# A change to a kernel

A Trainium2 kernel in raw Bass. Each change is traced through the code before it is run; then its result is given, and at the end why.

## The kernel

This version passes the check below. Parts that the changes do not touch are left out, as marked.

~~~python
import concourse.bass as bass
from concourse import mybir
from contextlib import ExitStack
# ... lines 4 to 9 stand in the diff
P = 128
def build(nc, x, ctxT, ctx, w_cq, w_c, w_q, b3, wlT, b_l, wr, br, w1, b1, w2, b2, out):
    N, D = x.shape
    Q = ctx.shape[0]
    E, _, F = w1.shape
    T = N // P
    QT = -(-Q // P)
    QF = Q // P
    QTAIL = Q - QF * P
    QP = QT * P
    FC = F // P
    CH = 512
    NCH = -(-Q // CH)
    GR = 2 * CH
    NG = -(-Q // GR)
    TW = GR // P
    TAILP = QP - (NG - 1) * GR
# ... lines 27 to 32 stand in the diff
    def tiles(e):
        return range(e * TW, min((e + 1) * TW, QT))
    es = ExitStack()
    with es:
        def sb(name, shape, dt=F32):
# ... lines 38 to 51 stand in the diff
        S = sb("S", [P, Q])
        Pf = sb("Pf", [P, 3, GR])
        Phl = sb("Phl", [P, 3, 2, GR], F16)
# ... lines 55 to 60 stand in the diff
        st = sb("st", [P, T, 6])
        rstd = sb("rstd", [P, T])
        sc1 = sb("sc1", [P, T])
        sc2 = sb("sc2", [P, T])
        mxp = sb("mxp", [P, NG])
        mx = sb("mx", [P, T])
        negb = sb("negb", [P, T])
# ... lines 68 to 70 left out
        otmp = sb("otmp", [P, D])
# ... lines 72 to 75 left out
        wl = sb("wl", [P, 4, D])
        blr = sb("blr", [1, D])
        Mrow = sb("Mrow", [P, T])
        m1 = sb("m1", [P, 1])
        m2 = sb("m2", [1, 1])
        nM = sb("nM", [P, 1])
        eb = sb("eb", [P, T])
        es1 = sb("es1", [P, 1])
        Bi = sb("Bi", [P, 1])
        q2c = sb("q2c", [P, 1])
# ... lines 86 to 104 stand in the diff
        psO = es.enter_context(nc.psum_tensor("psO", [P, CH], F32))
# ... lines 106 to 111 stand in the diff
        qtail_landed = sem("qtail_landed")
        late_landed = sem("late_landed")
        w1_landed = sem("w1_landed")
        w2_landed = sem("w2_landed")
        out_landed = sem("out_landed")
        consts_ready = sem("consts_ready")
        tail_zeroed = sem("tail_zeroed")
# ... lines 119 to 123 left out
        qTh_ready = sem("qTh_ready")
        qTl_ready = sem("qTl_ready")
# ... lines 126 to 134 left out
        high_done = sem("high_done")
        low_done = sem("low_done")
        low_pool_done = sem("low_pool_done")
        pv_done = sem("pv_done")
        o_small = sem("o_small")
        o_out = sem("o_out")
        post_pe = sem("post_pe")
# ... lines 142 to 152 stand in the diff
            j0, j1 = n * 8, min(n * 8 + 8, QT)
            return stageN[:, j0 * D:j1 * D].rearrange("p (j d) -> p j d", d=D), j0, j1
        LOW_POOL = (3,)
        LOW_DVE = [e for e in range(NG) if e not in LOW_POOL]
        def wait_low(eng, t, e):
            if e in LOW_POOL:
                eng.wait_ge(low_pool_done, t * len(LOW_POOL) + LOW_POOL.index(e) + 1)
            else:
                eng.wait_ge(low_done, t * len(LOW_DVE) + LOW_DVE.index(e) + 1)
        def piece(e):
            n, w = len(tiles(e)), cols(e, GR)[1] - e * GR
            buf = Phl[:, e % 3, :, :] if e < NG - 1 else Ptail[:, :, :]
            return (buf.rearrange("p a w -> p (a w)"), buf[:, 0, 0:w], buf[:, 1, 0:w],
                    PT[:, 2 * e * TW:2 * e * TW + 2 * n, :])
        @block.sync
        def _(sp):
            sp.dma_start(x_sb[:, :, :], x.rearrange("(t p) d -> p t d", p=P)).then_inc(x_landed, 16)
            for n in range(NG):
                a, b = cols(n, GR)
                sp.dma_start(stageT[:, a:b], ctxT[:, a:b]).then_inc(qT_landed[n], 16)
            for n in range(NG):
                j0, j1 = n * 8, min(n * 8 + 8, QF)
                sp.dma_start(stageN[:, j0 * D:j1 * D].rearrange("p (j d) -> p j d", d=D),
                             ctx[j0 * P:j1 * P, :].rearrange("(j p) d -> p j d", p=P)).then_inc(qn_landed[n], 16)
# ... lines 177 to 188 stand in the diff
                    sp.wait_ge(pv_done, (t - 1) * NG + e + 1)
                else:
                    sp.wait_ge(qn_ready, e + 1)
                src, _, _, dst = piece(e)
                sp.dma_start_transpose(dst, src).then_inc(pT_landed[e], 16)
# ... lines 194 to 204 stand in the diff
            nc.gpsimd.memset(ones[:, :], 1.0).then_inc(consts_ready, 1)
            pool.wait_ge(consts_ready, 2)
            nc.gpsimd.affine_select(out=idf[:, :], in_=idf[:, :], compare_op=ALU.not_equal, fill=1.0, base=0,
# ... lines 208 to 215 stand in the diff
                nc.gpsimd.tensor_tensor(qTl[:, a:b], stageT[:, a:b], qTh[:, a:b],
                                        ALU.subtract).then_inc(qTl_pool_ready, 1)
            for n in range(NG):
                pool.wait_ge(qnh_ready, n + 1)
# ... lines 220 to 231 stand in the diff
                act.dma_start(vecs[:, i:i + 1], v.rearrange("(p o) -> p o", o=1)).then_inc(small_landed, 16)
            act.dma_start(b3s[:, :], b3.rearrange("(p o) -> p o", o=1)).then_inc(small_landed, 16)
# ... lines 234 to 241 stand in the diff
                a, b = cols(n, GR)
                act.wait_ge(qT_landed[n], 16)
                nc.scalar.copy(qTh[:, a:b], stageT[:, a:b]).then_inc(qTh_ready, 1)
            for n in range(NG):
                act.wait_ge(qn_landed[n], 16)
                if n == NG - 1:
                    act.wait_ge(qtail_landed, 16)
                src, j0, j1 = ctx_rows(n)
                nc.scalar.copy(qn[:, j0:j1, 0, :], src).then_inc(qnh_ready, 1)
            def exp_piece(t, e):
# ... lines 252 to 256 left out
                elif not isinstance(t, int):
                    wait_low(act, t - 1, (NG - 1, 4, 5)[e])
                nc.scalar.activation(Pf[:, e % 3, 0:b - a], S[:, a:b], ACT.Exp, bias=negb[:, bass.ds(t, 1)],
                                     accum_out=Lp[:, bass.ds(t * NG + e, 1)]).then_inc(exp_done, 1)
            def high(t, e, has_prev):
                act.wait_ge(exp_done, t * NG + e + 1)
                if e == NG - 1 and has_prev:
# ... lines 264 to 269 stand in the diff
                    act.wait_ge(pT_landed[e + 3], 16 * t)
                _, hi, _, _ = piece(e)
                nc.scalar.copy(hi, Pf[:, e % 3, 0:hi.shape[1]]).then_inc(high_done, 1)
            def step(t, has_prev):
                for e in range(NG):
                    exp_piece(t, e)
                    high(t, e, has_prev)
            step(0, False)
            with act.Fori(1, T) as t:
                step(t, True)
            act.wait_ge(post_dve, 3)
            nc.scalar.activation(eb[:, :], Mrow[:, :], ACT.Exp, bias=nM[:, :],
# ... lines 282 to 296 stand in the diff
            def link(ins):
                chain[0] += 1
                ins.then_inc(dve_chain, 1)
                dve.wait_ge(dve_chain, chain[0])
            def layernorm(src, dst, done, sqrt_sem, sqrt_at, ready_sem):
                for t in range(T):
                    last = nc.vector.bn_stats(out=st[:, t, :], in_=src[:, t, :])
                link(last)
                for t in range(T):
                    last = nc.vector.bn_aggr(out=mv[:, t, :], in_=st[:, t, :])
                link(last)
                nc.vector.tensor_scalar(sc2[:, :], mv[:, :, 1], EPS, None, ALU.add).then_inc(ready_sem, 1)
                dve.wait_ge(sqrt_sem, sqrt_at)
                link(nc.vector.reciprocal(rstd[:, :], sc1[:, :]))
                link(nc.vector.tensor_tensor(sc1[:, :], rstd[:, :], rstd[:, :], ALU.mult))
                link(nc.vector.tensor_tensor(sc1[:, :], sc1[:, :], sc2[:, :], ALU.mult))
                link(nc.vector.tensor_scalar(sc1[:, :], sc1[:, :], -0.5, 1.5, ALU.mult, ALU.add))
                link(nc.vector.tensor_tensor(rstd[:, :], rstd[:, :], sc1[:, :], ALU.mult))
                for t in range(T):
                    nc.vector.tensor_scalar(dst[:, t, :], src[:, t, :], mv[:, t, 0:1], rstd[:, t:t + 1],
                                            ALU.subtract, ALU.mult).then_inc(done, 1)
            dve.wait_ge(x_landed, 16)
            layernorm(x_sb, c_sb, c_ready, sqrt_ready, 1, var_ready)
            dve.wait_ge(small_landed, 16 * NSMALL)
            link(nc.vector.tensor_scalar(vecs16[:, :], vecs[:, 0:2], GS, None, ALU.mult))
            nc.vector.tensor_copy(b3r[:, :], b3s[:, :].broadcast_to([3, T])).then_inc(g_ready, 1)
            for h in range(2):
                a, b = h * CH, (h + 1) * CH
                dve.wait_ge(cT_in_psum, h + 1)
                nc.vector.tensor_copy(cT[:, a:b], psT[h][:, :])
                link(nc.vector.tensor_scalar(g32[:, a:b], psT[h][:, :], vecs16[:, 0:1], vecs16[:, 1:2],
                                             ALU.mult, ALU.add))
                link(nc.vector.tensor_copy(gh[:, a:b], g32[:, a:b]))
                nc.vector.tensor_tensor(gl[:, a:b], g32[:, a:b], gh[:, a:b], ALU.subtract).then_inc(g_ready, 1)
            def low_qT(n):
                a, b = cols(n, GR)
                dve.wait_ge(qTh_ready, n + 1)
                nc.vector.tensor_tensor(qTl[:, a:b], stageT[:, a:b], qTh[:, a:b],
                                        ALU.subtract).then_inc(qTl_ready, 1)
            def scores(u, n, has_prev):
                a, b = cols(n, GR)
                dve.wait_ge(scores_in_psum, u * NG + n + 1)
                if has_prev:
# ... lines 340 to 342 left out
                nc.vector.tensor_scalar(out=S[:, a:b], in0=psS[n % 3][:, 0:b - a], scalar1=1.0 / GS, scalar2=None,
                                        op0=ALU.mult, op1=ALU.max,
                                        accum_out=mxp[:, n:n + 1]).then_inc(scores_out, 1)
            def row_max(u):
                dve.wait_ge(scores_out, (u + 1) * NG)
                nc.vector.tensor_reduce(out=mx[:, bass.ds(u, 1)], in_=mxp[:, :], axis=AX.X,
                                        op=ALU.max).then_inc(max_parts, 1)
                dve.wait_ge(max_parts, u + 1)
                nc.vector.tensor_scalar(negb[:, bass.ds(u, 1)], mx[:, bass.ds(u, 1)], -1.0, LIFT,
                                        ALU.mult, ALU.add).then_inc(negb_ready, 1)
            def low(t, e):
# ... lines 354 to 357 left out
                nc.vector.tensor_tensor(lo, Pf[:, e % 3, 0:hi.shape[1]], hi, ALU.subtract).then_inc(low_done, 1)
            def attended(t, odd):
                nc.vector.tensor_reduce(out=Ls[:, :], in_=Lp[:, bass.ds(t * NG, NG)], axis=AX.X,
                                        op=ALU.add).then_inc(o_small, 1)
# ... lines 362 to 365 left out
                nc.vector.tensor_scalar(otmp[:, :], psA[odd][:, 0:D], Li[:, :], None, ALU.mult).then_inc(o_small, 1)
                dve.wait_ge(o_small, 3 * t + 3)
                nc.vector.scalar_tensor_tensor(out=a_sb[:, bass.ts(t, D)], in0=psA[odd][:, D:2 * D], scalar=Li[:, :],
                                               in1=otmp[:, :], op0=ALU.mult, op1=ALU.add).then_inc(o_out, 1)
            def step(t, odd, has_prev, has_next):
                for e in range(NG):
                    if e == LAG and has_prev:
# ... lines 373 to 385 left out
            step(0, 0, False, True)
            with dve.Fori(1, T - 2, 2) as t:
                step(t, 1, True, True)
                step(t + 1, 0, True, True)
            step(T - 1, 1, True, False)
            attended(T - 1, 1)
            dve.wait_ge(post_pe, 1)
            link(nc.vector.tensor_tensor(Mrow[:, :], mx[:, :], psS[0][:, 0:T], ALU.add))
            nc.vector.tensor_reduce(out=m1[:, :], in_=Mrow[:, :], axis=AX.X, op=ALU.max).then_inc(post_dve, 1)
            dve.wait_ge(post_pe, 2)
            nc.vector.tensor_reduce(out=m2[:, :], in_=psS[1][0:1, 0:P], axis=AX.X, op=ALU.max).then_inc(post_dve, 1)
            dve.wait_ge(post_pe, 3)
            nc.vector.tensor_scalar(nM[:, :], psS[0][:, CH:CH + 1], -1.0, None, ALU.mult).then_inc(post_dve, 1)
            dve.wait_ge(post_pe, 4)
            link(nc.vector.reciprocal(Bi[:, :], psS[1][:, CH:CH + 1]))
            link(nc.vector.tensor_tensor(q2c[:, :], psO[:, 0:1], Bi[:, :], ALU.mult))
            dve.wait_ge(late_landed, 16 * NLATE)
            nc.vector.scalar_tensor_tensor(out=wc2[:, :], in0=wl[:, 3, :], scalar=q2c[:, :], in1=wl[:, 0, :],
                                           op0=ALU.mult, op1=ALU.add).then_inc(post_dve, 1)
            for h in range(2):
                a, b = h * CH, (h + 1) * CH
# ... lines 407 to 417 stand in the diff
                nc.vector.tensor_copy(x2T[:, h * CH:(h + 1) * CH], psT[h][:, :]).then_inc(post_dve, 1)
            dve.wait_ge(post_pe, 11)
            link(nc.vector.tensor_copy(rsc[:, :, :], psO[:, 0:T * E].rearrange("p (t e) -> p t e", e=E)))
# ... lines 421 to 446 stand in the diff
            for t in range(T):
                pe.wait_ge(c_ready, t + 1)
                last = nc.tensor.transpose(psT[t // 4][:, (t % 4) * P:(t % 4 + 1) * P], c_sb[:, t, :], idf[:, :])
                if t % 4 == 3:
                    last.then_inc(cT_in_psum, 1)
            def scores(u, c, has_prev):
                a, b = cols(c, CH)
                n = c // 2
                if c % 2 == 0:
                    if n >= 3:
                        pe.wait_ge(scores_out, u * NG + n - 2)
                    elif has_prev and n == 0:
                        pe.wait_ge(scores_out, u * NG)
                dst = psS[n % 3][:, (c % 2) * CH:(c % 2) * CH + b - a]
                g_h, g_l = gh[:, bass.ts(u, P)], gl[:, bass.ts(u, P)]
                nc.tensor.matmul(dst, g_h, qTh[:, a:b], start=True, stop=False)
                nc.tensor.matmul(dst, g_h, qTl[:, a:b], start=False, stop=False)
                last = nc.tensor.matmul(dst, g_l, qTh[:, a:b], start=False, stop=True)
                if c % 2 == 1 or c == NCH - 1:
                    last.then_inc(scores_in_psum, 1)
            def weighted(t, odd, e, has_prev):
                pe.wait_ge(pT_landed[e], 16 * (t + 1))
                if not has_prev:
                    pe.wait_ge(qn_ready, e + 1)
                if has_prev and e == 0 and (not isinstance(t, int) or t > 1):
                    pe.wait_ge(o_out, t - 1)
                n = len(tiles(e))
                for i, j in enumerate(tiles(e)):
                    nc.tensor.matmul(psA[odd][:, 0:2 * D], PT[:, 2 * e * TW + i, :],
                                     qn[:, j, :, :].rearrange("p a d -> p (a d)"),
                                     start=(j == 0), stop=False, skip_group_check=True)
                    last = nc.tensor.matmul(psA[odd][:, 0:D], PT[:, 2 * e * TW + n + i, :], qn[:, j, 0, :],
                                            start=False, stop=(j == QT - 1), skip_group_check=True)
                last.then_inc(pv_done, 1)
            def step(t, odd, has_prev, has_next):
                for e in range(NG):
# ... lines 483 to 485 left out
                    if e >= LAG:
                        weighted(t, odd, e - LAG, has_prev)
                    elif has_prev:
                        weighted(t - 1, 1 - odd, NG - LAG + e, True)
            pe.wait_ge(g_ready, 3)
            for c in range(NCH):
                if c % 2 == 0 and c // 2 in DVE_LOW:
                    pe.wait_ge(qTl_ready, DVE_LOW.index(c // 2) + 1)
                elif c % 2 == 0:
                    pe.wait_ge(qTl_pool_ready, POOL_LOW.index(c // 2) + 1)
                scores(0, c, False)
            step(0, 0, False, True)
            pe.wait_ge(qn_ready, NG)
            with pe.Fori(1, T - 2, 2) as t:
                step(t, 1, True, True)
                step(t + 1, 0, True, True)
            step(T - 1, 1, True, False)
# ... lines 503 to 505 left out
            nc.tensor.matmul(psS[0][:, 0:T], ones[0:3, :], b3r[:, :], start=True, stop=False, skip_group_check=True)
            for t in range(T):
                last = nc.tensor.matmul(psS[0][:, t:t + 1], cT[:, t * P:(t + 1) * P], vecs[:, 2:3],
                                        start=False, stop=(t == T - 1), skip_group_check=True)
            last.then_inc(post_pe, 1)
            pe.wait_ge(post_dve, 1)
            nc.tensor.transpose(psS[1][0:1, 0:P], m1[:, :], idf[:, :]).then_inc(post_pe, 1)
            pe.wait_ge(post_dve, 2)
            nc.tensor.matmul(psS[0][:, CH:CH + 1], ones[0:1, :], m2[:, :], start=True, stop=True).then_inc(post_pe, 1)
            pe.wait_ge(post_act, 1)
            pe.wait_ge(o_out, T)
            for t in range(T):
                nc.tensor.matmul(psO[:, 0:1], c_sb[:, t, :], eb[:, t:t + 1], start=(t == 0), stop=(t == T - 1))
            nc.tensor.matmul(psS[1][:, CH:CH + 1], ones[:, :], es1[:, :], start=True, stop=True).then_inc(post_pe, 1)
            for t in range(T):
                last = nc.tensor.transpose(psT[t // 4][:, (t % 4) * P:(t % 4 + 1) * P], a_sb[:, t * D:(t + 1) * D],
                                           idf[:, :])
                if t % 4 == 3:
                    last.then_inc(post_pe, 1)
            for h in range(2):
                pe.wait_ge(post_dve, 4 + h + 1)
                for j in range(4):
                    t = 4 * h + j
                    dst = psS[h][:, j * D:(j + 1) * D]
                    r = slice(t * P, (t + 1) * P)
                    nc.tensor.matmul(dst, ones[0:1, :], blr[:, :], start=True, stop=False)
                    nc.tensor.matmul(dst, cT[:, r], wc2[:, :], start=False, stop=False)
                    nc.tensor.matmul(dst, aT[:, r], wl[:, 1, :], start=False, stop=False)
                    last = nc.tensor.matmul(dst, caT[:, r], wl[:, 2, :], start=False, stop=True)
                last.then_inc(post_pe, 1)
            base = 7
            for t in range(T):
                pe.wait_ge(post_dve, base + t + 1)
                last = nc.tensor.transpose(psT[t // 4][:, (t % 4) * P:(t % 4 + 1) * P], x2n[:, t, :], idf[:, :])
                if t % 4 == 3:
                    last.then_inc(post_pe, 1)
            pe.wait_ge(post_dve, base + T + 2)
            for t in range(T):
                dst = psO[:, t * E:(t + 1) * E]
# ... lines 545 to 576 stand in the diff
    from concourse import mybir as _mybir
    from concourse.bass_utils import run_bass_kernel_spmd as _run
    a = {k: _np.asarray(v) for k, v in inputs.items()}
    arrays = {
        "in_x": a["x"][0],
        "in_ctxT": a["ctx_1024"][0].T,
        "in_ctx": a["ctx_1024"][0],
        "in_w_cq": a["L0_xattn_w_cq"],
        "in_w_c": a["L0_xattn_w_c"],
        "in_w_q": a["L0_xattn_w_q"],
        "in_b3": _np.stack([a["L0_xattn_b_cq"], a["L0_xattn_b_c"], a["L0_xattn_b_q"]]),
        "in_wlT": a["L0_xattn_W_l"].T,
        "in_b_l": a["L0_xattn_b_l"],
# ... lines 590 to 596 stand in the diff
    arrays = {k: _np.ascontiguousarray(v) for k, v in arrays.items()}
    nc = _bacc.Bacc("TRN2", target_bir_lowering=False, num_devices=1)
    args = [nc.dram_tensor(k, v.shape, _mybir.dt.from_np(v.dtype), kind="ExternalInput").ap()
            for k, v in arrays.items()]
    args.append(nc.dram_tensor("out_x", arrays["in_x"].shape, _mybir.dt.float32, kind="ExternalOutput").ap())
    build(nc, *args)
    r = _run(nc, [arrays], core_ids=[0])
    return r.results[0]["out_x"][None]
~~~

## The check

Each version is built for the chip and then run in the instruction-level simulator with its race detector on. The run must end, and the outputs must be finite and agree with the reference within bounds. A version can fail by a data race, a semaphore race, a deadlock, NaN or inf, wrong values, a read of memory that it has not written, or a refusal by the build. The simulator fills memory that was never written with NaN and refuses most reads of bytes that still belong to an earlier tile.

## Change 1, to the kernel above

~~~diff
--- before.py
+++ after.py
@@ -4,6 +4,7 @@
 import math
 F32 = mybir.dt.float32
 F16 = mybir.dt.float16
+I32 = mybir.dt.int32
 ACT = mybir.ActivationFunctionType
 ALU = mybir.AluOpType
 AX = mybir.AxisListType
@@ -27,6 +28,12 @@
     GS = 16.0
     LIFT = 14 * math.log(2.0)
     EPS = 1e-5
+    NB = T + E - 1
+    ROUTE_CONSTS = 17
+    ROW = 2 * D + 1
+    NOWHERE = 1 << 20
+    RING = 3
+    XRE = E * F + (F + D) + (F + D) // 2
     LAG = 4
     def cols(k, size):
         return k * size, min((k + 1) * size, Q)
@@ -38,14 +45,13 @@
             return es.enter_context(nc.sbuf_tensor(name, shape, dt))
         def sem(name):
             return es.enter_context(nc.semaphore(name))
-        x_sb = sb("x_sb", [P, T, D])
         c_sb = sb("c_sb", [P, T, D])
         cT = sb("cT", [P, N])
-        g32 = sb("g32", [P, N])
         gh = sb("gh", [P, N], F16)
         gl = sb("gl", [P, N], F16)
         stageT = sb("stageT", [P, Q])
-        w2f = sb("w2f", [P, E * FC * D])
+        w1p = sb("w1p", [P, 2, E * F], F16)
+        w2p = sb("w2p", [P, 2, E * F], F16)
         qTh = sb("qTh", [P, Q], F16)
         qTl = sb("qTl", [P, Q], F16)
         qn = sb("qn", [P, QT, 2, D], F16)
@@ -55,6 +61,7 @@
         Ptail = sb("Ptail", [P, 2, TAILP], F16)
         PT = sb("PT", [P, 2 * QT, P], F16)
         a_sb = sb("a_sb", [P, N])
+        g32 = a_sb
         idf = sb("idf", [P, P])
         ones = sb("ones", [P, P])
         mv = sb("mv", [P, T, 2])
@@ -86,19 +93,50 @@
         wc2 = sb("wc2", [P, D])
         wrs = sb("wrs", [P, E])
         brs = sb("brs", [1, E])
-        rsc = sb("rsc", [P, T, E])
-        rmx = sb("rmx", [P, T])
+        stageN = PT[:, :, :].rearrange("p j c -> p (j c)").bitcast(F32)
+        x_re = stageT[:, XRE:XRE + N].rearrange("p (t d) -> p t d", d=D)
+        b12 = stageT[:, XRE + N:XRE + N + (F + D) // 2].bitcast(F16)
+        pick = stageT[:, E * F:E * F + E * P // 2].bitcast(F16).rearrange("p (e w) -> p e w", w=P)
+        before = sb("before", [P, P], F16)
+        ones16 = sb("ones16", [P, P], F16)
         iota_e = sb("iota_e", [P, E])
-        cand = sb("cand", [P, T, E])
-        oneh = sb("oneh", [P, T, E])
-        b1s = sb("b1s", [P, E, FC])
-        b2s = sb("b2s", [1, E, D])
+        ints = sb("ints", [P, NB * E], I32)
+        kedge = sb("kedge", [P, E, T])
+        slot_no = sb("slot_no", [P, NB, E])
+        tri = sb("tri", [P, E, E])
+        token = sb("token", [P, T], I32)
+        ids = sb("ids", [P, RING], I32)
+        aT, caT = S[:, 0:N], S[:, N:2 * N]
+        at = [0]
+        def carve(n, dt=F32):
+            at[0] += n
+            return S[:, at[0] - n:at[0]].bitcast(dt) if dt != F32 else S[:, at[0] - n:at[0]]
+        xblk = carve(RING * D).rearrange("p (r d) -> p r d", d=D)
+        rest = carve(NB * (D + 1)).rearrange("p (b w) -> p b w", w=D + 1)
+        hf = carve(RING * F).rearrange("p (r f) -> p r f", f=F)
+        more = carve(E * T).rearrange("p (a b) -> p a b", b=T)
+        rank = carve(T * E).rearrange("p (a b) -> p a b", b=E)
+        rsc = carve(T * E).rearrange("p (a b) -> p a b", b=E)
+        cand = carve(T * E).rearrange("p (a b) -> p a b", b=E)
+        past = carve(NB * E).rearrange("p (a b) -> p a b", b=E)
+        oneh = carve(T * E // 2, F16).rearrange("p (a b) -> p a b", b=E)
+        nblk, sblk, eblk = carve(E), carve(E), carve(E)
+        posf, rmx, bexpf = carve(T), carve(T), carve(NB)
+        pos, bexp = carve(T, I32), carve(NB, I32)
+        empty = Phl[:, 2, :, :].rearrange("p a w -> p (a w)").bitcast(F32)[:, 0:ROW]
+        Pc = Phl[:, :, :, :].rearrange("p r a w -> p (r a w)")
+        hp = Pc[:, 0:RING * 2 * F].rearrange("p (r a f) -> p r a f", r=RING, a=2)
+        xTp = Pc[:, RING * 2 * F:RING * 2 * F + RING * 2 * P].rearrange("p (r a w) -> p r a w", r=RING, a=2)
+        pay = Pf[:, :, :].rearrange("p r w -> p (r w)")[:, 0:T * ROW].rearrange("p (t w) -> p t w", w=ROW)
+        x2n = pay[:, :, 0:D]
+        x1 = pay[:, :, D:2 * D]
         stageN = PT[:, :, :].rearrange("p j c -> p (j c)").bitcast(F32)
-        aT, caT = S[:, 0:N], S[:, N:2 * N]
-        hT = S[:, 2 * N:2 * N + 2 * FC * CH].rearrange("p (a f n) -> p a f n", a=2, f=FC)
-        x1 = Pf[:, 0, :].rearrange("p (t d) -> p t d", d=D)
-        x2n = Pf[:, 1, :].rearrange("p (t d) -> p t d", d=D)
-        x2T = Pf[:, 2, :]
+        x2T = stageN[:, 0:N]
+        yf = stageT[:, 0:RING * D].rearrange("p (r d) -> p r d", d=D)
+        yt = stageT[:, RING * D:2 * RING * D].rearrange("p (r d) -> p r d", d=D)
+        x_sb = Pf[:, 0, :].rearrange("p (t d) -> p t d", d=D)
+        b12f = stageT[0:40, E * F:E * F + F + D]
+        b12t = stageT[0:40, E * F + F + D:E * F + F + D + (F + D) // 2].bitcast(F16)
         psS = [es.enter_context(nc.psum_tensor(f"psS{i}", [P, GR], F32)) for i in range(3)]
         psX = es.enter_context(nc.psum_tensor("psX", [P, CH], F32))
         psT = [psS[2][:, 0:CH], psS[2][:, CH:GR], psX]
@@ -106,6 +144,7 @@
         psA = [psO, psX]
         bankS = [psS[0][:, 0:CH], psS[0][:, CH:GR], psS[1][:, 0:CH], psS[1][:, CH:GR]]
         x_landed = sem("x_landed")
+        x_re_landed = sem("x_re_landed")
         small_landed = sem("small_landed")
         qT_landed = [sem(f"qT_landed{n}") for n in range(NG)]
         qn_landed = [sem(f"qn_landed{n}") for n in range(NG)]
@@ -142,11 +181,36 @@
         post_dve = sem("post_dve")
         post_act = sem("post_act")
         dve_chain = sem("dve_chain")
+        route_consts = sem("route_consts")
+        w_high = sem("w_high")
+        w_low = sem("w_low")
+        b12_landed = sem("b12_landed")
+        b12_ready = sem("b12_ready")
+        empty_ready = sem("empty_ready")
+        slots_emptied = sem("slots_emptied")
+        tokens_ready = sem("tokens_ready")
+        route_ready = sem("route_ready")
+        experts_ready = sem("experts_ready")
+        pos_ready = sem("pos_ready")
+        rows_sent = sem("rows_sent")
+        x_blk_landed = [sem(f"x_blk_landed{i}") for i in range(RING)]
+        rest_landed = sem("rest_landed")
+        xT_in_psum = sem("xT_in_psum")
+        xT_high = sem("xT_high")
+        xT_low = sem("xT_low")
         h_in_psum = sem("h_in_psum")
         gelu_done = sem("gelu_done")
+        h_high = sem("h_high")
+        h_low = sem("h_low")
         y_in_psum = sem("y_in_psum")
-        y_added = sem("y_added")
+        y_part = sem("y_part")
+        y_ready = sem("y_ready")
+        y_landed = [sem(f"y_landed{i}") for i in range(RING)]
+        xs = nc.dram_tensor("rows_by_expert", [NB * P, ROW], F32).ap()
         block = es.enter_context(nc.Block())
+        psH = [psS[i][:, 0:CH] for i in range(RING)]
+        psY = [psS[i][:, CH:CH + 2 * D] for i in range(RING)]
+        psXT = [psX, psO, psX]
         POOL_LOW = (3, 5)
         DVE_LOW = [n for n in range(NG) if n not in POOL_LOW]
         def ctx_rows(n):
@@ -177,12 +241,17 @@
             sp.wait_ge(tail_zeroed, 1)
             sp.dma_start(stageN[0:QTAIL, QF * D:QT * D], ctx[QF * P:Q, :]).then_inc(qtail_landed, 16)
             sp.dma_start(wl[:, :, :], wlT.rearrange("(k p) o -> p k o", p=P)).then_inc(late_landed, 16)
+            sp.wait_ge(empty_ready, 2)
+            sp.dma_start(xs.rearrange("(k p) w -> p k w", p=P),
+                         empty[:, :].unsqueeze(1).broadcast_to([P, NB, ROW])).then_inc(slots_emptied, 16)
             sp.wait_ge(qTl_ready, len(DVE_LOW))
             sp.wait_ge(qTl_pool_ready, len(POOL_LOW))
             sp.dma_start(stageT[:, 0:E * F].rearrange("p (e f) -> p e f", f=F),
                          w1.rearrange("e h f -> h e f")).then_inc(w1_landed, 16)
-            sp.dma_start(w2f[:, :].rearrange("p (e k d) -> p e k d", k=FC, d=D),
-                         w2.rearrange("e (k p) d -> p e k d", p=P)).then_inc(w2_landed, 16)
+            sp.dma_start(x_re, x.rearrange("(t p) d -> p t d", p=P)).then_inc(x_re_landed, 16)
+            for r in (0, 32):
+                sp.dma_start(b12f[r:r + E, 0:F], b1).then_inc(b12_landed, 16)
+                sp.dma_start(b12f[r:r + E, F:F + D], b2).then_inc(b12_landed, 16)
             def transpose(t, e, has_prev):
                 wait_low(sp, t, e)
                 if has_prev:
@@ -194,11 +263,22 @@
             for t in range(T):
                 for e in range(NG):
                     transpose(t, e, t > 0)
-            sp.wait_ge(y_added, 2 * E * 4 + 1)
-            sp.dma_start(out.rearrange("(t p) d -> p t d", p=P), x1[:, :, :]).then_inc(out_landed, 16)
-            sp.wait_ge(out_landed, 16)
+                if t == T // 2 - 1:
+                    sp.wait_ge(w_low, T // 2)
+                    sp.dma_start(stageT[:, 0:E * F].rearrange("p (e k d) -> p e k d", k=FC, d=D),
+                                 w2.rearrange("e (k p) d -> p e k d", p=P)).then_inc(w2_landed, 16)
+            sp.wait_ge(rows_sent, 16 * T)
+            for i in range(RING):
+                sp.dma_start(xblk[:, i, :], xs[i * P:(i + 1) * P, 0:D]).then_inc(x_blk_landed[i], 16)
+            sp.dma_start(rest[:, :, :],
+                         xs.rearrange("(b p) w -> p b w", p=P)[:, :, D:ROW]).then_inc(rest_landed, 16)
+            with sp.Fori(0, NB // RING - 1) as k:
+                for i in range(RING):
+                    sp.wait_ge(xT_in_psum, k * RING + i + 1)
+                    sp.dma_start(xblk[:, i, :],
+                                 xs[bass.ds((k * RING + RING + i) * P, P), 0:D]).then_inc(x_blk_landed[i], 16)
         NSMALL = 6
-        NLATE = 4
+        NLATE = 2
         @block.gpsimd
         def _(pool):
             nc.gpsimd.memset(idf[:, :], 0.0).then_inc(consts_ready, 1)
@@ -208,8 +288,10 @@
                                     pattern=[[-1, P]], channel_multiplier=1).then_inc(consts_ready, 1)
             nc.gpsimd.memset(stageN[:, QF * D:QT * D], 0.0).then_inc(tail_zeroed, 1)
             nc.gpsimd.memset(Ptail[:, :, :], 0.0).then_inc(consts_ready, 1)
-            for e in range(E):
-                nc.gpsimd.memset(iota_e[:, e:e + 1], float(e)).then_inc(consts_ready, 1)
+            nc.gpsimd.memset(empty[:, :], 0.0).then_inc(empty_ready, 1)
+            pool.wait_ge(empty_ready, 1)
+            nc.gpsimd.iota(empty[:, 2 * D:ROW].bitcast(I32), pattern=[[0, 1]], base=NOWHERE,
+                           channel_multiplier=0).then_inc(empty_ready, 1)
             for n in POOL_LOW:
                 a, b = cols(n, GR)
                 pool.wait_ge(qTh_ready, n + 1)
@@ -220,12 +302,69 @@
                 src, j0, j1 = ctx_rows(n)
                 nc.gpsimd.tensor_tensor(qn[:, j0:j1, 1, :], src, qn[:, j0:j1, 0, :],
                                         ALU.subtract).then_inc(qn_ready, 1)
-            with pool.Fori(0, T) as t:
+            step = [0]
+            def then(ins):
+                step[0] += 1
+                ins.then_inc(route_consts, 1)
+                pool.wait_ge(route_consts, step[0])
+            def numbers(dst, n, pattern, base=0):
+                then(nc.gpsimd.iota(ints[:, 0:n], pattern=pattern, base=base, channel_multiplier=0))
+                then(nc.gpsimd.tensor_copy(dst, ints[:, 0:n]))
+            numbers(iota_e[:, :], E, [[1, E]])
+            numbers(kedge[:, :, :].rearrange("p e k -> p (e k)"), E * T, [[0, E], [P, T]])
+            numbers(slot_no[:, :, :].rearrange("p b e -> p (b e)"), NB * E, [[1, NB], [0, E]])
+            then(nc.gpsimd.memset(tri[:, :, :], 1.0))
+            then(nc.gpsimd.affine_select(out=tri[:, :, :], in_=tri[:, :, :], compare_op=ALU.is_gt, fill=0.0, base=0,
+                                         pattern=[[1, E], [-1, E]], channel_multiplier=0))
+            then(nc.gpsimd.memset(ones16[:, :], 1.0))
+            then(nc.gpsimd.affine_select(out=before[:, :], in_=ones16[:, :], compare_op=ALU.is_gt, fill=0.0, base=0,
+                                         pattern=[[1, P]], channel_multiplier=-1))
+            then(nc.gpsimd.iota(token[:, :], pattern=[[P, T]], base=0, channel_multiplier=1))
+            then(nc.gpsimd.memset(b12[:, :], 0.0))
+            pool.wait_ge(b12_landed, 64)
+            then(nc.gpsimd.tensor_copy(b12[0:E, :], b12f[0:E, :]))
+            then(nc.gpsimd.tensor_copy(b12t[32:32 + E, :], b12f[32:32 + E, :]))
+            nc.gpsimd.tensor_tensor(b12[32:32 + E, :], b12f[32:32 + E, :], b12t[32:32 + E, :],
+                                    ALU.subtract).then_inc(b12_ready, 1)
+            pool.wait_ge(b12_ready, 1)
+            then(nc.gpsimd.memset(pick[:, :, :], 0.0))
+            for r in (0, 32):
+                then(nc.gpsimd.affine_select(out=pick[:, :, :], in_=pick[:, :, :], compare_op=ALU.not_equal, fill=1.0,
+                                             base=-r, pattern=[[-1, E], [0, P]], channel_multiplier=1))
+            WC = E * F // (T // 2)
+            def beside(t, first, parts, landed):
+                at = pool.snap((t - first) * WC, min_val=0, max_val=E * F - WC)
                 for e in LOW_POOL:
                     pool.wait_ge(high_done, t * NG + e + 1)
                     _, hi, lo, _ = piece(e)
                     nc.gpsimd.tensor_tensor(lo, Pf[:, e % 3, 0:hi.shape[1]], hi,
                                             ALU.subtract).then_inc(low_pool_done, 1)
+                src = stageT[:, bass.ds(at, WC)]
+                pool.wait_ge(landed, 16)
+                nc.gpsimd.tensor_copy(parts[:, 0, bass.ds(at, WC)], src).then_inc(w_high, 1)
+                pool.wait_ge(w_high, t + 1)
+                nc.gpsimd.tensor_tensor(parts[:, 1, bass.ds(at, WC)], src,
+                                        parts[:, 0, bass.ds(at, WC)], ALU.subtract).then_inc(w_low, 1)
+            with pool.Fori(0, T // 2) as t:
+                beside(t, 0, w1p, w1_landed)
+            with pool.Fori(T // 2, T) as t:
+                beside(t, T // 2, w2p, w2_landed)
+            pool.wait_ge(post_dve, 15)
+            nc.gpsimd.tensor_copy(pay[:, :, 2 * D:ROW].bitcast(I32), token[:, :].unsqueeze(2)).then_inc(tokens_ready, 1)
+            pool.wait_ge(tokens_ready, 1)
+            pool.wait_ge(slots_emptied, 16)
+            pool.wait_ge(pos_ready, 1)
+            for t in range(T):
+                pool.indirect_dma_start(out=xs, out_offset=bass.IndirectOffsetOnAxis(ap=pos[:, t:t + 1], axis=0),
+                                        in_=pay[:, t, :], in_offset=None).then_inc(rows_sent, 16)
+            for b in range(NB):
+                i = b % RING
+                pool.wait_ge(y_ready, b + 1)
+                pool.indirect_dma_start(out=out, out_offset=bass.IndirectOffsetOnAxis(ap=ids[:, i:i + 1], axis=0),
+                                        in_=yf[:, i, :], in_offset=None, bounds_check=N - 1,
+                                        oob_is_err=False).then_inc(y_landed[i], 16)
+            for i in range(RING):
+                pool.wait_ge(y_landed[i], 16 * (NB // RING))
         @block.scalar
         def _(act):
             for i, v in enumerate((w_cq, w_q, w_c)):
@@ -234,8 +373,6 @@
             act.dma_start(blr[:, :], b_l.rearrange("(o d) -> o d", o=1)).then_inc(small_landed, 16)
             act.dma_start(brs[:, :], br.rearrange("(o d) -> o d", o=1)).then_inc(small_landed, 16)
             act.dma_start(wrs[:, :], wr).then_inc(late_landed, 16)
-            act.dma_start(b2s[:, :, :], b2.rearrange("(o e) d -> o e d", o=1)).then_inc(late_landed, 16)
-            act.dma_start(b1s[:, :, :], b1.rearrange("p (e k) -> p e k", k=FC)).then_inc(late_landed, 16)
             act.wait_ge(var_ready, 1)
             nc.scalar.activation(sc1[:, :], sc2[:, :], ACT.Sqrt).then_inc(sqrt_ready, 1)
             for n in range(NG):
@@ -264,6 +401,8 @@
                     act.wait_ge(pT_landed[e], 16 * t)
                 elif e == NG - 1:
                     act.wait_ge(consts_ready, 4)
+                elif e == 2 and not has_prev:
+                    act.wait_ge(slots_emptied, 16)
                 elif e >= 3:
                     act.wait_ge(pT_landed[e - 3], 16 * (t + 1))
                 elif has_prev:
@@ -282,15 +421,28 @@
                                  accum_out=es1[:, :]).then_inc(post_act, 1)
             act.wait_ge(post_dve, 7)
             nc.scalar.activation(sc1[:, :], sc2[:, :], ACT.Sqrt).then_inc(post_act, 1)
-            act.wait_ge(late_landed, 16 * NLATE)
-            for i in range(2 * E):
-                e, h = i // 2, i % 2
-                for f in range(FC):
-                    act.wait_ge(h_in_psum, i * FC + f + 1)
-                    if i >= 2 and f == 0:
-                        act.wait_ge(y_in_psum, (i - 1) * 4)
-                    nc.scalar.activation(hT[:, i % 2, f, :], bankS[f], ACT.Gelu,
-                                         bias=b1s[:, e, f:f + 1]).then_inc(gelu_done, 1)
+            def x_high(b, i):
+                act.wait_ge(xT_in_psum, b + 1)
+                if not isinstance(b, int) or b >= RING:
+                    act.wait_ge(h_in_psum, b - RING + 1)
+                nc.scalar.copy(xTp[:, i, 0, :], psXT[i][:, 0:P]).then_inc(xT_high, 1)
+            def hidden(b, i):
+                act.wait_ge(h_in_psum, b + 1)
+                if not isinstance(b, int) or b >= RING:
+                    act.wait_ge(h_low, b - RING + 1)
+                    act.wait_ge(y_in_psum, b - RING + 1)
+                nc.scalar.activation(hf[:, i, :], psH[i], ACT.Gelu).then_inc(gelu_done, 1)
+                act.wait_ge(gelu_done, b + 1)
+                nc.scalar.copy(hp[:, i, 0, :], hf[:, i, :]).then_inc(h_high, 1)
+            for i in range(RING):
+                x_high(i, i)
+            hidden(0, 0)
+            hidden(1, 1)
+            with act.Fori(0, NB // RING - 1) as k:
+                for i in range(RING):
+                    x_high(k * RING + RING + i, i)
+                    hidden(k * RING + 2 + i, (2 + i) % RING)
+            hidden(NB - 1, (NB - 1) % RING)
         @block.vector
         def _(dve):
             chain = [0]
@@ -407,11 +559,12 @@
                 dve.wait_ge(post_pe, 5 + h)
                 link(nc.vector.tensor_copy(aT[:, a:b], psT[h][:, :]))
                 nc.vector.tensor_tensor(caT[:, a:b], aT[:, a:b], cT[:, a:b], ALU.mult).then_inc(post_dve, 1)
+            dve.wait_ge(x_re_landed, 16)
             for h in range(2):
                 dve.wait_ge(post_pe, 7 + h)
                 link(nc.vector.tensor_tensor(x1[:, 4 * h:4 * h + 4, :],
                                              psS[h][:, 0:CH].rearrange("p (t d) -> p t d", d=D),
-                                             x_sb[:, 4 * h:4 * h + 4, :], ALU.add))
+                                             x_re[:, 4 * h:4 * h + 4, :], ALU.add))
             layernorm(x1, x2n, post_dve, post_act, 2, post_dve)
             for h in range(2):
                 dve.wait_ge(post_pe, 9 + h)
@@ -421,26 +574,64 @@
             link(nc.vector.tensor_reduce(out=rmx[:, :], in_=rsc[:, :, :], axis=AX.X, op=ALU.max))
             link(nc.vector.tensor_tensor(cand[:, :, :], rsc[:, :, :],
                                          rmx[:, :].unsqueeze(2).broadcast_to([P, T, E]), ALU.is_lt))
-            dve.wait_ge(consts_ready, 4 + E)
+            dve.wait_ge(route_consts, ROUTE_CONSTS)
             iob = iota_e[:, :].unsqueeze(1).broadcast_to([P, T, E])
             link(nc.vector.tensor_scalar(cand[:, :, :], cand[:, :, :], float(E), None, ALU.mult))
             link(nc.vector.tensor_tensor(cand[:, :, :], cand[:, :, :], iob, ALU.add))
             link(nc.vector.tensor_reduce(out=rmx[:, :], in_=cand[:, :, :], axis=AX.X, op=ALU.min))
             link(nc.vector.tensor_tensor(oneh[:, :, :], iob,
                                          rmx[:, :].unsqueeze(2).broadcast_to([P, T, E]), ALU.is_equal))
-            nadd = 0
-            for i in range(2 * E):
-                e, h = i // 2, i % 2
-                dve.wait_ge(y_in_psum, 4 * i + 4)
-                for j in range(4):
-                    t = 4 * h + j
-                    if i >= 2:
-                        dve.wait_ge(y_added, 4 * (i - 2) + j + 1)
-                    nc.vector.scalar_tensor_tensor(out=x1[:, t, :], in0=psT[i % 2][:, j * D:(j + 1) * D],
-                                                   scalar=oneh[:, t, e:e + 1], in1=x1[:, t, :],
-                                                   op0=ALU.mult, op1=ALU.add).then_inc(y_added, 1)
-            dve.wait_ge(y_added, 8 * E)
-            nc.vector.tensor_copy(sc1[:, 0:1], sc2[:, 0:1]).then_inc(y_added, 1)
+            dve.wait_ge(post_pe, 12)
+            link(nc.vector.tensor_tensor(more[:, :, :], psS[1][:, 0:E].unsqueeze(2).broadcast_to([P, E, T]),
+                                         kedge[:, :, :], ALU.is_gt))
+            link(nc.vector.tensor_reduce(out=nblk[:, :], in_=more[:, :, :], axis=AX.X, op=ALU.add))
+            link(nc.vector.tensor_tensor(more[:, :, :], tri[:, :, :],
+                                         nblk[:, :].unsqueeze(1).broadcast_to([P, E, E]), ALU.mult))
+            link(nc.vector.tensor_reduce(out=sblk[:, :], in_=more[:, :, :], axis=AX.X, op=ALU.add))
+            link(nc.vector.tensor_tensor(eblk[:, :], sblk[:, :], nblk[:, :], ALU.add))
+            link(nc.vector.tensor_scalar(sblk[:, :], sblk[:, :], float(P), None, ALU.mult))
+            link(nc.vector.tensor_tensor(rank[:, :, :], psS[0][:, 0:T * E].rearrange("p (t e) -> p t e", e=E),
+                                         sblk[:, :].unsqueeze(1).broadcast_to([P, T, E]), ALU.add))
+            link(nc.vector.tensor_tensor(rank[:, :, :], rank[:, :, :], oneh[:, :, :], ALU.mult))
+            link(nc.vector.tensor_reduce(out=posf[:, :], in_=rank[:, :, :], axis=AX.X, op=ALU.add))
+            nc.vector.tensor_copy(pos[:, :], posf[:, :]).then_inc(pos_ready, 1)
+            link(nc.vector.tensor_tensor(past[:, :, :], eblk[:, :].unsqueeze(1).broadcast_to([P, NB, E]),
+                                         slot_no[:, :, :], ALU.is_le))
+            link(nc.vector.tensor_reduce(out=bexpf[:, :], in_=past[:, :, :], axis=AX.X, op=ALU.add))
+            nc.vector.tensor_scalar(bexp[:, :], bexpf[:, :], float(E - 1), None, ALU.min).then_inc(experts_ready, 1)
+            def x_low(b, i):
+                dve.wait_ge(xT_high, b + 1)
+                nc.vector.tensor_tensor(xTp[:, i, 1, :], psXT[i][:, 0:P], xTp[:, i, 0, :],
+                                        ALU.subtract).then_inc(xT_low, 1)
+            def hidden_low(b, i):
+                dve.wait_ge(h_high, b + 1)
+                nc.vector.tensor_tensor(hp[:, i, 1, :], hf[:, i, :], hp[:, i, 0, :], ALU.subtract).then_inc(h_low, 1)
+            def finish(b, i):
+                dve.wait_ge(y_in_psum, b + 1)
+                nc.vector.tensor_tensor(yt[:, i, :], psY[i][:, 0:D], rest[:, bass.ds(b, 1), 0:D], ALU.add)\
+                    .then_inc(y_part, 1)
+                dve.wait_ge(y_part, b + 1)
+                nc.vector.tensor_copy(ids[:, i:i + 1], rest[:, bass.ds(b, 1), D:D + 1].bitcast(I32))
+                nc.vector.tensor_tensor(yf[:, i, :], psY[i][:, D:2 * D], yt[:, i, :], ALU.add).then_inc(y_ready, 1)
+            for i in range(RING):
+                x_low(i, i)
+            hidden_low(0, 0)
+            hidden_low(1, 1)
+            dve.wait_ge(rest_landed, 16)
+            for i in range(RING):
+                x_low(RING + i, i)
+                hidden_low(2 + i, (2 + i) % RING)
+                finish(i, i)
+            with dve.Fori(1, NB // RING - 1) as k:
+                for i in range(RING):
+                    x_low(k * RING + RING + i, i)
+                    hidden_low(k * RING + 2 + i, (2 + i) % RING)
+                    dve.wait_ge(y_landed[i], 16 * k)
+                    finish(k * RING + i, i)
+            hidden_low(NB - 1, (NB - 1) % RING)
+            for b in range(NB - RING, NB):
+                dve.wait_ge(y_landed[b % RING], 16 * (b // RING))
+                finish(b, b % RING)
         @block.tensor
         def _(pe):
             pe.wait_ge(consts_ready, 3)
@@ -545,32 +736,74 @@
                 nc.tensor.matmul(dst, ones[0:1, :], brs[:, :], start=True, stop=False)
                 last = nc.tensor.matmul(dst, x2T[:, t * P:(t + 1) * P], wrs[:, :], start=False, stop=True)
             last.then_inc(post_pe, 1)
-            def down(i):
-                e, h = i // 2, i % 2
-                pe.wait_ge(gelu_done, (i + 1) * FC)
-                if i >= 2:
-                    pe.wait_ge(y_added, 4 * (i - 1))
-                for j in range(4):
-                    dst = psT[i % 2][:, j * D:(j + 1) * D]
-                    nc.tensor.matmul(dst, ones[0:1, :], b2s[:, e, :], start=True, stop=False)
-                    for f in range(FC):
-                        last = nc.tensor.matmul(dst, hT[:, i % 2, f, j * P:(j + 1) * P],
-                                                w2f[:, (e * FC + f) * D:(e * FC + f + 1) * D],
-                                                start=False, stop=(f == FC - 1))
-                    last.then_inc(y_in_psum, 1)
-            pe.wait_ge(w1_landed, 16)
-            for i in range(2 * E):
-                e, h = i // 2, i % 2
+            pe.wait_ge(post_dve, 18)
+            nc.tensor.matmul(psS[0][:, 0:T * E], before[:, :], oneh[:, :, :].rearrange("p t e -> p (t e)"),
+                             start=True, stop=False)
+            for t in range(T - 1):
+                nc.tensor.matmul(psS[0][:, (t + 1) * E:T * E], ones16[:, :],
+                                 oneh[:, t, :].unsqueeze(1).broadcast_to([P, T - 1 - t, E]),
+                                 start=False, stop=(t == T - 2), skip_group_check=True)
+            for t in range(T):
+                last = nc.tensor.matmul(psS[1][:, 0:E], ones16[:, :], oneh[:, t, :], start=(t == 0), stop=(t == T - 1))
+            last.then_inc(post_pe, 1)
+            def turn(b, i):
+                pe.wait_ge(x_blk_landed[i], 16 * (b // RING + 1) if isinstance(b, int) else 16 * (b[0] + 1))
+                n = b if isinstance(b, int) else b[0] * RING + b[1]
+                if not isinstance(b, int) or n >= 2:
+                    pe.wait_ge(xT_low, n - 1 if i != 1 else n - 2) if not (isinstance(n, int) and n < 3 and i == 1) else None
+                nc.tensor.transpose(psXT[i][:, 0:P], xblk[:, i, :], idf[:, :]).then_inc(xT_in_psum, 1)
+            def expert(b):
+                return pe.value_load(bexp[0:1, bass.ds(b, 1)], min_val=0, max_val=E - 1)
+            def up(b, i, fresh):
+                e = expert(b)
+                pe.wait_ge(xT_low, b + 1)
+                if not fresh:
+                    pe.wait_ge(gelu_done, b - RING + 1)
+                pe.wait_ge(b12_ready, 1)
                 for f in range(FC):
-                    if i >= 1:
-                        pe.wait_ge(gelu_done, (i - 1) * FC + f + 1)
-                    nc.tensor.matmul(bankS[f], stageT[:, e * F + f * P:e * F + (f + 1) * P],
-                                     x2T[:, h * CH:(h + 1) * CH], start=True, stop=True).then_inc(h_in_psum, 1)
-                if i == 1:
-                    pe.wait_ge(w2_landed, 16)
-                if i >= 1:
-                    down(i - 1)
-            down(2 * E - 1)
+                    dst = psH[i][:, f * P:(f + 1) * P]
+                    w_h, w_l = (w1p[:, a, bass.ds(e * F + f * P, P)] for a in range(2))
+                    nc.tensor.matmul(dst, w_h, xTp[:, i, 0, :], start=True, stop=False)
+                    nc.tensor.matmul(dst, w_h, xTp[:, i, 1, :], start=False, stop=False)
+                    nc.tensor.matmul(dst, w_l, xTp[:, i, 0, :], start=False, stop=False)
+                    last = nc.tensor.matmul(dst, b12[:, f * P:(f + 1) * P],
+                                            pick[:, bass.ds(e, 1), :].rearrange("p o w -> p (o w)"),
+                                            start=False, stop=True)
+                last.then_inc(h_in_psum, 1)
+            def down(b, i, fresh):
+                e = expert(b)
+                pe.wait_ge(h_low, b + 1)
+                if not fresh:
+                    pe.wait_ge(y_ready, b - RING + 1)
+                for f in range(FC):
+                    nc.tensor.matmul(psY[i].rearrange("p (a d) -> p a d", a=2), hp[:, i, 0, f * P:(f + 1) * P],
+                                     w2p[:, :, bass.ds(e * F + f * P, P)],
+                                     start=(f == 0), stop=False, skip_group_check=True)
+                    nc.tensor.matmul(psY[i][:, 0:D], hp[:, i, 1, f * P:(f + 1) * P],
+                                     w2p[:, 0, bass.ds(e * F + f * P, P)],
+                                     start=False, stop=False, skip_group_check=True)
+                nc.tensor.matmul(psY[i][:, 0:D], pick[:, bass.ds(e, 1), :].rearrange("p o w -> p (o w)"),
+                                 b12[:, F:F + D], start=False, stop=True, skip_group_check=True).then_inc(y_in_psum, 1)
+            pe.wait_ge(b12_ready, 1)
+            pe.wait_ge(route_consts, ROUTE_CONSTS)
+            pe.wait_ge(w_low, T)
+            for i in range(RING):
+                turn(i, i)
+            pe.wait_ge(experts_ready, 1)
+            up(0, 0, True)
+            up(1, 1, True)
+            for i in range(RING):
+                turn(RING + i, i)
+                up(2 + i, (2 + i) % RING, i == 0)
+                down(i, i, True)
+            with pe.Fori(1, NB // RING - 1) as k:
+                for i in range(RING):
+                    turn((k + 1, i), i)
+                    up(k * RING + 2 + i, (2 + i) % RING, False)
+                    down(k * RING + i, i, False)
+            up(NB - 1, (NB - 1) % RING, False)
+            for b in range(NB - RING, NB):
+                down(b, b % RING, False)
 def kernel(**inputs):
     import numpy as _np
     import concourse.bacc as _bacc
@@ -590,7 +823,7 @@
         "in_wr": a["L0_ffn_wr"],
         "in_br": a["L0_ffn_br"],
         "in_w1": a["L0_ffn_w1"],
-        "in_b1": a["L0_ffn_b1"].reshape(8, 4, 128).transpose(2, 0, 1).reshape(128, 32),
+        "in_b1": a["L0_ffn_b1"],
         "in_w2": a["L0_ffn_w2"],
         "in_b2": a["L0_ffn_b2"],
     }
~~~

### Trace

1. The diff, hunk by hunk.
 - Header: `I32` and constants, among them NB = T+E-1, RING = 3, ROW = 2D+1 and `XRE`.
 - Buffers: `x_sb`, `g32`, `w2f`, `b1s`, `b2s`, `rsc`, `cand` and `oneh` lose their own space. `w1p`, `w2p`, `before`, `ones16`, `ints` and others arrive. Views are carved from `S`, `stageT`, `PT`, `Pf` and `Phl`; `g32 = a_sb`.
 - Semaphores: about 25 new names, plus `xs` in DRAM and `psH`, `psY`, `psXT`.
 - SP: fills `xs`, reloads x, loads b1, b2 and w2, then streams expert blocks.
 - Pool: routing constants, biases, weight splits, scatter to `xs`, scatter to `out`.
 - ACT: high halves and Gelu per block.
 - DVE: residual from `x_re`, ranks, positions, block experts, low halves, final sums.
 - PE: counting matmuls after `pe.wait_ge(post_dve, 18)`, then `turn`, `up` and `down`.
 - Host: `in_b1` unreshaped.

2. Sizes. `psA[odd][:, D:2 * D]`, four transposes of P columns per bank, two banks' worth and the old `reshape(8, 4, 128)` give E = 8, F = 512, FC = 4, D = 128, T = 8. NB = 15 is a multiple of RING, so NB // RING = 5. The tuple `(NG - 1, 4, 5)[e]` pairs slots e%3 with their last users, which gives NG = 7 and Q above 6144.

3. Carves. `S`: 384 + 1935 + 1536 + 64×4 + 120 + 32 + 24 + 8 + 8 + 15 + 8 + 15 = 4341 floats, inside Q. `pay` takes 8×257 = 2056 of the 3072 floats of `Pf`. `hp` takes 3072 and `xTp` 768 of the 6144 halves of `Phl`. `XRE` = 4096+640+320 = 5056, so `x_re` is columns 5056..6080 and `b12` is 6080..6400 of `stageT`. These fit if Q is at least 6400; Q is not printed. The space total cannot be formed for the same reason.

4. `x_sb` on `Pf[:, 0, :]`: could `exp_piece(0, 0)` overwrite x before the layernorm reads it? The exponent's bias `negb` follows the row max, which needs scores, which need `g_ready`, which needs `cT_in_psum`, which needs all eight `c_ready`. The last read is therefore ordered before the write. The residual now reads `x_re`, guarded by `dve.wait_ge(x_re_landed, 16)`.

5. `g32 = a_sb`: the first `a_sb` write comes from `attended`, after PE weighted sums that follow `pe.wait_ge(g_ready, 3)`. The last `g32` readers carry those `g_ready` increments, so this alias holds.

6. `empty` lies in `Phl` slot 2. Its fill is followed by `sp.wait_ge(empty_ready, 2)`, and ACT's first write of that slot is behind `act.wait_ge(slots_emptied, 16)`. Ordered.

7. Pool's `memset(b12)` writes `stageT` 6080..6400. Who still reads these columns? ACT's `qTh` copies are finished, since Pool has waited on `qnh_ready` up to 7. Piece 5 is Pool's own. Piece 6 starts at 6144 and belongs to `DVE_LOW`; its reader is DVE's `low_qT(6)`, whose completion is `qTl_ready`. Pool's waits before the memset are `consts_ready`, `empty_ready`, `qTh_ready`, `qnh_ready` and `route_consts`; none follows `qTl_ready`. The `b12_landed` wait, which would imply it through SP, comes one line after the memset. On the printed lines the pair is unordered. In time, DVE needs only a few short operations after `qTh_ready`, while Pool must first finish seven subtractions of up to 1024 elements per partition plus the constants, so a bad value is unlikely. It is a possible race that a detector of ordering may report; the call of `low_qT` is left out.

8. `ROUTE_CONSTS`: `numbers` ×3 gives 6, `tri` 2, `ones16` 1, `before` 1, `token` 1, `b12` memset 1, two copies 2, `pick` memset 1, two selects 2. The total is 17, equal to the constant.

9. Weight splitting: `WC` = 4096/4 = 1024. `w_high` is waited at t+1 with t from 0 to 7, one increment per trip. SP reloads w2 after `w_low` 4, when the last read of w1 is done. SP has issued transposes for t = 0..3 by then, which Pool's trips 0..3 need. The order is consistent.

10. `post_dve` by hand, from the DVE block in order. `m1` gives 1, `m2` 2, `nM` 3, `wc2` 4. The two `caT` products give 5 and 6. In `layernorm(x1, x2n, post_dve, post_act, 2, post_dve)` the `sc2` line gives 7, matching `act.wait_ge(post_dve, 7)`. Its eight normalisations give 8..15, matching PE's `base + t + 1` and Pool's `post_dve, 15`. The two `x2T` copies give 16 and 17, matching `pe.wait_ge(post_dve, base + T + 2)` = 17.

11. PE then executes `pe.wait_ge(post_dve, 18)`. Which instruction makes the eighteenth increment? The candidate is `oneh`, the operand of the next matmul. It is written `link(nc.vector.tensor_tensor(oneh[:, :, :], iob, ...` and `link` does `ins.then_inc(dve_chain, 1)` only. The `rsc`, `rmx` and `cand` lines also use `link`.

12. Could a later line supply it? The next DVE line is `dve.wait_ge(post_pe, 12)`. PE's `post_pe` stands at 11 after the router matmuls: 1, 2, 3, 4 for the reductions and sums, 5, 6 for aT, 7, 8 for W_l, 9, 10 for x2n, 11 for the router. The twelfth increment is on the matmul after the wait for 18. After `post_pe` 12 DVE increments `dve_chain`, `pos_ready`, `experts_ready`, `xT_low`, `h_low`, `y_part` and `y_ready`, never `post_dve`. ACT and Pool only wait on `post_dve`.

13. Could an omitted attention line add one? Any such increment would shift every earlier target; the former kernel's targets 1..17 match the printed increments exactly and end at 17. Nothing remains for 18.

14. State at the stop: PE holds at 18 with `post_dve` at 17, DVE holds at 12 with `post_pe` at 11, Pool holds on `pos_ready`, SP holds on `rows_sent`, ACT holds on `xT_in_psum`. No engine can move.

15. The rest, briefly. `up` waits `gelu_done` for the ring slot, `down` waits `y_ready`, and the last `finish` waits on `y_landed` 16×4. Two scatters in flight never share a `y_landed` semaphore, because each slot is waited before its reuse, which the Trainium skill asks for: one semaphore per in-flight slot. `psH` and `psY` sit in different banks of each `psS`.

16. Weighing. The missing eighteenth increment stops every schedule before any expert work. The `b12` memset of step 7 executes earlier, but its overlap with the DVE read is only possible, and its reader's call is not printed. An unformed space total is a smaller risk. The forecast is that the run does not end, with PE and DVE waiting on each other.

Verdict before the run: it deadlocks (chance of passing: 3 in 100).

### Result

The version failed with a data race.

~~~text
RaceCondition: Single-core race (core 0)
WRITE(stageT) without proper synchronization with prior op READ(stageT) which is DVE instruction #50, but this WRITE is only synchronized with DVE instructions through #17.
Prior Instruction I-870 : DVE TensorTensor wait:S[qTh_ready]>=7 out=[dt.float16@qTl_set+6144:[[6404, 128], [1, 260]]] in=[dt.float32@stageT_set+6144:[[6404, 128], [1, 260]], dt.float16@qTh_set+6144:[[6404, 128], [1, 260]]] op=AluOpType.subtract  update:S[qTl_ready]++1
Current Instruction I-351 :  PL Memset wait:S[route_consts]>=11 out=[dt.float16@stageT_set+12160:[[12808, 128], [1, 640]]] mode=Const constant=0  update:S[route_consts]++1
~~~

## Why change 1 failed

Another version passed the same check. Against the failing version (the hunks that bear on the fault; 3 others are left out):

~~~diff
--- before.py
+++ after.py
@@ -320,8 +320,8 @@
             then(nc.gpsimd.affine_select(out=before[:, :], in_=ones16[:, :], compare_op=ALU.is_gt, fill=0.0, base=0,
                                          pattern=[[1, P]], channel_multiplier=-1))
             then(nc.gpsimd.iota(token[:, :], pattern=[[P, T]], base=0, channel_multiplier=1))
+            pool.wait_ge(b12_landed, 64)
             then(nc.gpsimd.memset(b12[:, :], 0.0))
-            pool.wait_ge(b12_landed, 64)
             then(nc.gpsimd.tensor_copy(b12[0:E, :], b12f[0:E, :]))
             then(nc.gpsimd.tensor_copy(b12t[32:32 + E, :], b12f[32:32 + E, :]))
             nc.gpsimd.tensor_tensor(b12[32:32 + E, :], b12f[32:32 + E, :], b12t[32:32 + E, :],
@@ -579,8 +579,8 @@
             link(nc.vector.tensor_scalar(cand[:, :, :], cand[:, :, :], float(E), None, ALU.mult))
             link(nc.vector.tensor_tensor(cand[:, :, :], cand[:, :, :], iob, ALU.add))
             link(nc.vector.tensor_reduce(out=rmx[:, :], in_=cand[:, :, :], axis=AX.X, op=ALU.min))
-            link(nc.vector.tensor_tensor(oneh[:, :, :], iob,
-                                         rmx[:, :].unsqueeze(2).broadcast_to([P, T, E]), ALU.is_equal))
+            nc.vector.tensor_tensor(oneh[:, :, :], iob, rmx[:, :].unsqueeze(2).broadcast_to([P, T, E]),
+                                    ALU.is_equal).then_inc(post_dve, 1)
             dve.wait_ge(post_pe, 12)
             link(nc.vector.tensor_tensor(more[:, :, :], psS[1][:, 0:E].unsqueeze(2).broadcast_to([P, E, T]),
                                          kedge[:, :, :], ALU.is_gt))
~~~

Pool's `then(nc.gpsimd.memset(b12[:, :], 0.0))` stands before `pool.wait_ge(b12_landed, 64)`. `b12` is a view of `stageT` columns 6080 to 6400: the message's fp16 offset 12160 is float 6080, and 640 halves are 320 floats. I-870 is the subtraction of `low_qT(6)`, reading `stageT` columns 6144 to 6404, so 256 columns overlap.

Before the memset Pool has waited on `qTh_ready`, `qnh_ready` and its own chains, none of which follows a DVE read of `stageT`. "#17" likely reaches Pool through ACT's `act.wait_ge(var_ready, 1)`: 8 `bn_stats`, 8 `bn_aggr` and the `sc2` line are 17 DVE instructions.

The repair puts the wait before the memset. SP issues the four `b12_landed` DMAs (4 × 16 = 64) only after `sp.wait_ge(qTl_ready, len(DVE_LOW))`, so the full 64 implies that the read has finished. That is a cure, not a silencing.

The message gives the rule: a write must be synchronized with the earlier read. A chip is exposed too, since the Trainium skill's overview calls unsynchronized concurrent access to one memory a real hazard. A late DVE read would find zeros, so the last columns' `qTl` would become minus `qTh`; the likely timing makes it rare (not run).

The trace in hindsight. Step 7 found the exact pair and the missing wait. Step 16 then ranked it wrongly: "its overlap with the DVE read is only possible". That assumed the check needs the accesses to meet in time. The detector objects to missing order, so the report is certain once the memset executes, and the memset comes long before the wait for 18. Step 7's remark that the call of `low_qT` is unseen was also no reason for doubt: SP's `sp.wait_ge(qTl_ready, len(DVE_LOW))` needs all five subtractions, and `DVE_LOW` contains 6.

The deadlock of steps 11 to 14 follows from the printed counts, though this run stopped before it (not run). The passing version does not have it: `oneh` now ends in `.then_inc(post_dve, 1)`, the eighteenth increment.

Step 15 passed over `turn`. With slots 0 and 2 both on `psX`, slot 0 waits `xT_low` for `n - 1`, which does not cover the reads of block n - 1 in the same bank: a further unordered pair (not run).

To carry over. When a dead buffer's columns are reused for new data, check that the first write, an initialising memset included, stands after a wait or an explicit drain that implies the last read on every engine, the writing engine included. Where the check is by ordering, rank such a pair by when the write executes, not by how likely the overlap is.
